# A change to a kernel

A Trainium2 kernel in raw Bass. Each change is traced through the code before it is run; then its result is given, and at the end why.

## The inputs

From the reference program:

~~~python
kernel_name = 'mk_metaformer_d2_conv_nhwc768_r4_f30307'
~~~

The reference program's inputs, by name, type and shape:

~~~text
x: float32 [4, 32, 32, 192]
L0_conv_qkv_w: float32 [576, 192]
L0_conv_qkv_b: float32 [576]
L0_conv_proj_w: float32 [192, 192]
L0_conv_proj_b: float32 [192]
L0_conv_rel_pos_h: float32 [63, 16]
L0_conv_rel_pos_w: float32 [63, 16]
L0_ffn_gate_w: float32 [8, 192]
L0_ffn_gate_bank: float32 [8, 192, 384]
L0_ffn_up_bank: float32 [8, 192, 384]
L0_ffn_down_bank: float32 [8, 384, 192]
L1_conv_qkv_w: float32 [576, 192]
L1_conv_qkv_b: float32 [576]
L1_conv_proj_w: float32 [192, 192]
L1_conv_proj_b: float32 [192]
L1_conv_rel_pos_h: float32 [63, 16]
L1_conv_rel_pos_w: float32 [63, 16]
L1_ffn_ln1_g: float32 [192]
L1_ffn_ln1_b: float32 [192]
L1_ffn_in_w: float32 [576, 192]
L1_ffn_in_b: float32 [576]
L1_ffn_out_w: float32 [192, 192]
L1_ffn_out_b: float32 [192]
L1_ffn_mlp_w1: float32 [192, 768]
L1_ffn_mlp_b1: float32 [768]
L1_ffn_mlp_w2: float32 [768, 192]
L1_ffn_mlp_b2: float32 [192]
L1_ffn_ln2_g: float32 [192]
L1_ffn_ln2_b: float32 [192]
L1_ffn_gate_w: float32 [4, 192]
L1_ffn_gate_b: float32 [4]
L1_ffn_exp_w1: float32 [4, 192, 768]
L1_ffn_exp_b1: float32 [4, 768]
L1_ffn_exp_w2: float32 [4, 768, 192]
L1_ffn_exp_b2: float32 [4, 192]
~~~

## The kernel

This version passes the check below. Parts that the changes do not touch are left out, as marked.

~~~python
from contextlib import ExitStack
import numpy as np
import concourse.bass as bass
from concourse import mybir
F32 = mybir.dt.float32
F16 = mybir.dt.float16
U32 = mybir.dt.uint32
ALU = mybir.AluOpType
ACT = mybir.ActivationFunctionType
AX = mybir.AxisListType
B, SIDE, C, NH, HD = 4, 32, 192, 12, 16
L = SIDE * SIDE
T = B * L
P = 128
TILES = T // P
CHUNK = 512
C0, C1 = P, C - P
GROUPS = 3
GH = NH // GROUPS
GW = GH * HD
KT = L // P
QSIDE = SIDE // 2
# ... lines 23 to 25 left out
HALF, HALVES = C // 2, 2 * B
R_REL = 0
R_QK = 64
R_MAX = 96
R_LOW = 97
R_END = R_LOW + HD
QUARTERS = 4
def ts(i, n):
    return bass.ts(i, n)
class Pool:
# ... lines 36 to 39 left out
    def __exit__(self, *what):
        if what[0] is None:
            nc, sems = self.nc, self.sems
            with nc.Block() as block:
                @block.sync
                def _(sp):
# ... lines 46 to 48 left out
    def sb(self, name, width, dt=F32, parts=P):
        return self.stack.enter_context(self.nc.sbuf_tensor(f"{self.name}_{name}", [parts, width], dt))
    def ps(self, name, width=CHUNK):
        return self.stack.enter_context(self.nc.psum_tensor(f"{self.name}_{name}", [P, width], F32))
    def sem(self, name):
        s = self.stack.enter_context(self.nc.semaphore(f"{self.name}_{name}"))
        self.sems.append(s)
        return s
# ... lines 57 to 63 left out
def layer_norm(nc, name, src, eps, stats, turned_to, ident, gain=None, shift=None, parts=None):
    with Pool(nc, name) as m:
        mean, mdiff, vsum, var, std, rstd = (m.sb(n, TILES) for n in ("mean", "mdiff", "vsum", "var", "std", "rstd"))
        s_chain, s_std = m.sem("chain"), m.sem("std")
        s_norm, s_turned, s_evac = m.sem("norm"), m.sem("turned"), m.sem("evac")
        s_hi, s_lo, s_f32 = m.sem("hi"), m.sem("lo"), m.sem("f32")
        nrm = [m.sb(f"nrm{u}", 4 * C) for u in range(2)]
# ... lines 71 to 73 left out
        with nc.Block() as block:
            @block.vector
            def _(dve):
# ... lines 77 to 103 left out
                if parts is not None:
                    xa_hi, xa_lo, xb = parts
# ... lines 106 to 113 left out
                    dve.wait_ge(s_lo, TILES // 2)
            @block.scalar
            def _(act):
                act.wait_ge(s_chain, VAR)
                act.activation(std[:, :], var[:, :], ACT.Sqrt).then_inc(s_std, 1)
                with act.Fori(0, TILES // 8) as it:
                    for u in range(2):
                        act.wait_ge(s_turned, it * 2 + (u + 3))
                        cols = ts(it * 2 + u, CHUNK)
                        for k, (tile, n) in enumerate(((t0[u], C0), (t1[u], C1))):
                            scale = 1.0 if gain is None else gain[0:n, k:k + 1]
                            bias = 0.0 if shift is None else shift[0:n, k:k + 1]
                            act.activation(turned_to[k][0:n, cols], tile[0:n, :], ACT.Identity,
                                           bias=bias, scale=scale).then_inc(s_f32, 1)
                            if parts is not None:
                                act.activation(parts[2 * k][0:n, cols], tile[0:n, :], ACT.Identity,
                                               bias=bias, scale=scale).then_inc(s_hi, 1)
                        act.wait_ge(s_f32, it * 4 + (2 * u + 2))
                        if parts is not None:
                            act.wait_ge(s_hi, it * 4 + (2 * u + 2))
                        act.sem_inc(s_evac, 2)
            @block.tensor
            def _(pe):
                pe.sem_inc(s_evac, 4)
                with pe.Fori(0, TILES // 8) as it:
                    for u in range(2):
                        pe.wait_ge(s_norm, it * 8 + (4 * u + 4))
                        pe.wait_ge(s_evac, it * 4 + (2 * u + 2))
                        for j in range(4):
                            pe.transpose(t0[u][:, j * P:(j + 1) * P], nrm[u][:, j * C:j * C + C0], ident)
# ... lines 144 to 150 stand in the diff
    CHUNKS = T // CHUNK
# ... lines 152 to 158 stand in the diff
    with Pool(nc, name) as m:
        if rel:
            sent = m.sb("sent", 4 * T, F16)
            rhi, rlo = ([[sent[:, (2 * i + k) * T:(2 * i + k + 1) * T], t[:, k * T:(k + 1) * T]] for k in range(2)]
                        for i, t in enumerate(spare))
            wide = sent[:, :].bitcast(F32)
        else:
            wide = m.sb("wide", 2 * TC * C)[:, :]
        room = [wide[:, k * TC * C:(k + 1) * TC * C] for k in range(2 + (2 * LAG if back else 0))]
        nrm, ring = room[0:2], [room[2 + 2 * r:4 + 2 * r] for r in range(LAG if back else 0)]
        high, low = m.sb("high", GROUPS * T, F16), m.sb("low", GROUPS * T, F16)
# ... lines 170 to 178 stand in the diff
            mean0, rstd0 = m.sb("mean0", TILES), m.sb("rstd0", TILES)
        t0, t1 = m.ps("t0"), m.ps("t1")
# ... lines 181 to 187 stand in the diff
        s_init, s_th, s_tabs = m.sem("init"), m.sem("th"), m.sem("tabs")
        s_add, s_inner, s_stats = m.sem("add"), m.sem("inner"), m.sem("stats")
# ... lines 190 to 196 stand in the diff
            tab = [m.sb(f"tab{k}", REACH, parts=GW) for k in range(2)]
            th = [m.sb(f"th{k}", REACH, F16) for k in range(2)]
# ... lines 199 to 209 stand in the diff
            return slice(b * NH + g * GH, b * NH + (g + 1) * GH)
        def store_qk(queue, b, g, s, done):
            for part, buf in enumerate((high, low)):
                queue.dma_start(scratch["qk"][s, heads_of(b, g), part, :, :],
                                buf[s * GW:(s + 1) * GW, g * T + b * L:g * T + (b + 1) * L]).then_inc(done, 16)
        def store_rel(queue, g, k, b, half, part, bufs):
            rows = scratch["rel"][k, heads_of(b, g), half, part]
            queue.dma_start(rows.rearrange("h r n -> r h n"),
                            bufs[k][g % 2][C1 * half:C1 * (half + 1), b * L:(b + 1) * L]
                            ).then_inc(kept["rel"][k][g], 16)
        with nc.Block() as block:
            @block.sync
            def _(sp):
                if load:
                    for b in range(B):
                        sp.dma_start(src[:, b * KT * C:(b + 1) * KT * C].rearrange("p (t f) -> p t f", t=KT),
                                     load["x"][b * L:(b + 1) * L, :].rearrange("(t p) f -> p t f", p=P)
                                     ).then_inc(s_x[b], 16)
                        if b == 0:
                            sp.dma_start(ident, load["ident"]).then_inc(s_ident, 16)
                sp.dma_start(raw_a[:, 0:2 * C], w["wqk"][0:C0, :]).then_inc(s_w, 16)
                sp.dma_start(raw_a[:, 2 * C:W], w["wv"][0:C0, :]).then_inc(s_w, 16)
                for half in range(2):
# ... lines 233 to 240 stand in the diff
                            sp.dma_start(raw[k][h * HD:(h + 1) * HD, :], w[key]).then_inc(s_tab, 16)
                    sp.dma_start(own[:, :], w["own"]).then_inc(s_tab, 16)
                for b in range(B):
                    for g in range(GROUPS):
                        sp.wait_ge(s_lo, (2 * b + 1) * GROUPS + g + 1)
                        for s in range(2 if rel else 1):
                            store_qk(sp, b, g, s, kept["qk"][g])
                if rel:
                    for g in range(GROUPS):
# ... lines 250 to 255 left out
            def _(pool):
                def gather(c):
                    if c >= LAG:
                        pool.wait_ge(s_add, 2 * TC * (c - LAG + 1))
                    for k in range(2):
                        for j in range(TC):
                            t = c * TC + j
                            pool.indirect_dma_start(
                                ring[c % LAG][k][:, j * C:(j + 1) * C], None, scratch["yd"][:, :],
                                bass.IndirectOffsetOnAxis(back["give"][:, k * TILES + t:k * TILES + t + 1], 0)
                                ).then_inc(back["sems"][c], 16)
                if back:
                    gather(0)
                pool.memset(bl[C1:P, :], 0.0).then_inc(s_zero, 1)
                pool.memset(ones[:, :], 1.0).then_inc(s_zero, 1)
# ... lines 271 to 273 left out
                if load:
                    pool.dma_start(load["ident16"], load["a"]["ident16"]).then_inc(s_const, 16)
                    pool.dma_start(load["iota"], load["a"]["iota"].broadcast_to([P, 8])).then_inc(s_const, 16)
                    for k, key in enumerate(("ln1_g", "ln1_b", "ln2_g", "ln2_b")):
                        pool.dma_start(load["cols"][:, 2 * k:2 * k + 1], load["a"][key][0:C0, :]).then_inc(s_const, 16)
                        pool.dma_start(load["cols"][0:C1, 2 * k + 1:2 * k + 2],
                                       load["a"][key][C0:C, :]).then_inc(s_const, 16)
# ... lines 281 to 284 left out
                if not rel:
                    for b in range(B):
                        for g in range(GROUPS):
                            pool.wait_ge(s_lo, (2 * b + 1) * GROUPS + g + 1)
                            store_qk(pool, b, g, 1, kept["keys"])
            @block.tensor
            def _(pe):
                def turn_over(c):
                    pe.wait_ge(s_norm, TC * (c + 1))
                    if c:
                        pe.wait_ge(s_xlo, 2 * c)
                    for j in range(TC):
                        pe.transpose(t0[:, j * P:(j + 1) * P], nrm[c % 2][:, j * C:j * C + C0], ident)
                        ins = pe.transpose(t1[0:C1, j * P:(j + 1) * P], nrm[c % 2][:, j * C + C0:(j + 1) * C], ident)
                    ins.then_inc(s_turned, 1)
                def turned(c, g):
                    cols, wide, n = slice(c * CHUNK, (c + 1) * CHUNK), slice(g * P, (g + 1) * P), c * GROUPS + g
                    if g == 0:
# ... lines 303 to 308 stand in the diff
                    pe.matmul(bank, ah[:, wide], xa_lo[:, cols], start=False, stop=False)
                    pe.matmul(bank, bh[:, wide], xb[:, cols], start=False, stop=False)
                    pe.matmul(bank, bl[:, wide], xb[:, cols], start=False, stop=False)
                    pe.matmul(bank, cl[:, wide], ones[:, :], start=False, stop=True).then_inc(s_qk, 1)
                def values(t):
                    if t >= 3:
                        pe.wait_ge(s_vt, t - 2)
                    bank, tokens = vp[t % 3][:, 0:C], slice(t * P, (t + 1) * P)
                    pe.matmul(bank, xa_hi[:, tokens], ah[:, 2 * C:W], start=True, stop=False)
# ... lines 318 to 338 stand in the diff
                pe.wait_ge(s_zero, 5)
                pe.wait_ge(s_th, 3)
                pe.wait_ge(s_vt, TILES)
                pe.wait_ge(s_lo, CHUNKS * GROUPS)
                for g in range(GROUPS):
# ... lines 344 to 350 stand in the diff
                                pe.wait_ge(s_rlo, n - 7)
                            for j in range(4):
                                r = 4 * qq + j
                                reach = slice((SIDE - 1 - r) * GH, (2 * SIDE - 1 - r) * GH)
                                wh, wl = th[k][:, reach], tl[k][:, reach]
                                out = row_bank(rp[n % 8], k, j)
                                if k:
                                    both = column_of(by_x[g], r)
                                    pe.matmul(out, wh, both, start=True, stop=False)
# ... lines 360 to 366 left out
            def _(dve):
                half = stats[:, :].rearrange("p (t s) -> p s t", s=6)
                def spread(first, count, center, done):
                    s = slice(first, first + count)
                    dve.tensor_tensor(center[:, s], half[:, 1, s], half[:, 4, s], ALU.add).then_inc(s_mom, 1)
                    dve.tensor_tensor(mdiff[:, s], half[:, 1, s], half[:, 4, s], ALU.subtract).then_inc(s_mom, 1)
# ... lines 373 to 381 left out
                def settle(first, count, center, factor, done):
# ... lines 383 to 394 left out
                    dve.scalar_tensor_tensor(out=away[:, s], in0=center[:, s], scalar=-1.0, in1=factor[:, s],
                                             op0=ALU.mult, op1=ALU.mult).then_inc(s_rstd, 1)
                sets = 1 if hidden else 0
                def prepare(c):
                    if back:
                        dve.wait_ge(back["sems"][c], 16 * 2 * TC)
                        for k in range(2):
                            if k:
                                dve.wait_ge(s_add, 2 * TC * c + TC)
                            for j in range(TC):
                                t = TC * c + j
                                cols = slice(t * C, (t + 1) * C)
                                dve.scalar_tensor_tensor(out=src[:, cols], in0=ring[c % LAG][k][:, j * C:(j + 1) * C],
                                                         scalar=back["top"][:, k * TILES + t:k * TILES + t + 1],
                                                         in1=src[:, cols], op0=ALU.mult, op1=ALU.add).then_inc(s_add, 1)
                        dve.wait_ge(s_add, 2 * TC * (c + 1))
                    if TC * c % SET:
                        return
                    tiles = range(TC * c, TC * c + SET)
                    if load:
                        dve.wait_ge(s_x[c // 2], 16)
                    if hidden:
                        for t in tiles:
                            dve.tensor_scalar(src[:, ts(t, C)], hidden["x"][:, ts(t, C)], mean0[:, t:t + 1],
                                              rstd0[:, t:t + 1], ALU.subtract, ALU.mult).then_inc(s_inner, 1)
                        dve.wait_ge(s_inner, TC * c + SET)
                    for t in tiles:
                        dve.bn_stats(stats[:, ts(t, 6)], src[:, ts(t, C)]).then_inc(s_stats, 1)
                    dve.wait_ge(s_stats, TC * c + SET)
                    spread(TC * c, SET, mean, TC * c // SET + sets)
# ... lines 425 to 439 stand in the diff
                    if hidden:
                        dve.wait_ge(s_f32, 2 * c + 2)
                    upper, under = (t[:, cols] for t in hidden["turned"]) if hidden else (t0[:, :], t1[:, :])
                    dve.tensor_tensor(xa_lo[:, cols], upper, xa_hi[:, cols], ALU.subtract).then_inc(s_xlo, 1)
# ... lines 444 to 462 stand in the diff
                    spread(0, TILES, mean0, 0)
                    settle(0, TILES, mean0, rstd0, 0)
                    dve.wait_ge(s_rstd, 5)
                else:
                    if load:
                        prepare(0)
                dve.wait_ge(s_w, 7 * 16)
                for t in (raw_a, raw_b, raw_c):
                    dve.tensor_scalar(queries_of(t), queries_of(t), float(HD) ** -0.5, None, ALU.mult).then_inc(s_q, 1)
                if not load:
                    prepare(0)
                finish(0)
                dve.wait_ge(s_wh, 4)
                for n, (raws, tops, lows) in enumerate(((raw_a[:, :], ah[:, :], al[:, :]),
                                                        (raw_b[0:C1, :], bh[0:C1, :], bl[0:C1, :]),
# ... lines 478 to 492 stand in the diff
                            dims = [GW, 2 * SIDE - 1, GH]
                            dve.tensor_tensor(tab[k][:, :].rearrange("p (i h) -> p i h", h=GH),
                                              raw[k][:, :].unsqueeze(2).broadcast_to(dims),
                                              own[:, :].unsqueeze(1).broadcast_to(dims), ALU.mult).then_inc(s_init, 1)
                    if rel and c == 3:
                        dve.wait_ge(s_th, 2)
                        for k in range(2):
                            dve.tensor_tensor(tl[k][0:GW, :], tab[k][:, :], th[k][0:GW, :],
                                              ALU.subtract).then_inc(s_tabs, 1)
                if rel:
                    for n in range(GROUPS * 16):
                        u, k, qq = n // 16 % 2, n // 8 % 2, n % 8
                        dve.wait_ge(s_rhi, n + 1)
                        out_of, out, top = rel_views(rp[n % 8], rlo[k][u], rhi[k][u], k, qq)
                        dve.tensor_tensor(out, out_of, top, ALU.subtract).then_inc(s_rlo, 1)
                dve.wait_ge(s_vt, TILES)
            @block.scalar
            def _(act):
                sets = 1 if hidden else 0
                def root(first, count, done):
                    s = slice(first, first + count)
# ... lines 514 to 523 stand in the diff
                    for j in range(TC):
                        t = TC * c + j
                        act.activation(nrm[c % 2][:, j * C:(j + 1) * C], src[:, ts(t, C)], ACT.Identity,
                                       bias=away[:, t:t + 1], scale=rstd[:, t:t + 1]).then_inc(s_norm, 1)
                def high_parts(c):
                    cols = slice(c * CHUNK, (c + 1) * CHUNK)
                    act.wait_ge(s_turned, c + 1)
                    for k, (tile, n, out) in enumerate(((t0, C0, xa_hi), (t1, C1, xb))):
                        if hidden:
                            gain, shift = hidden["gain"][0:n, k:k + 1], hidden["shift"][0:n, k:k + 1]
                            act.activation(hidden["turned"][k][0:n, cols], tile[0:n, :], ACT.Identity, bias=shift,
                                           scale=gain).then_inc(s_f32, 1)
                            act.activation(out[0:n, cols], tile[0:n, :], ACT.Identity, bias=shift,
                                           scale=gain).then_inc(s_xhi, 1)
                        else:
                            act.activation(out[0:n, cols], tile[0:n, :], ACT.Identity).then_inc(s_xhi, 1)
                def high_of(c, g):
                    n = c * GROUPS + g
# ... lines 542 to 555 stand in the diff
                    root(0, SET, 0)
                act.wait_ge(s_q, 3)
                act.activation(ah[:, :], raw_a[:, :], ACT.Identity, scale=W_SCALE).then_inc(s_wh, 1)
                act.activation(bh[:, :], raw_b[:, :], ACT.Identity, scale=W_SCALE).then_inc(s_wh, 1)
# ... lines 560 to 576 stand in the diff
                            act.activation(th[k][0:GW, :], tab[k][:, :], ACT.Identity).then_inc(s_th, 1)
# ... lines 578 to 584 stand in the diff
                        if old_g >= 0:
                            act.wait_ge(s_rhi, old_g * 16 + 8 * old_k + 8)
                        if g == 2:
                            act.wait_ge(kept["rel"][k][0], 256 * (past + 1))
                        for qq in range(8):
                            n = g * 16 + 8 * k + qq
                            act.wait_ge(s_rel, n + 1)
                            out_of, out, _ = rel_views(rp[n % 8], rhi[k][g % 2], rhi[k][g % 2], k, qq)
                            act.activation(out, out_of, ACT.Identity).then_inc(s_rhi, 1)
                            if old_g >= 0:
                                store_rel(act, old_g, old_k, qq // 2, qq % 2, 0, rhi)
                act.wait_ge(s_rhi, GROUPS * 16)
# ... lines 597 to 609 left out
        src = bank[:, :].rearrange("p (b s m) -> p b s m", b=B, s=2)
# ... lines 611 to 613 left out
        src = bank[:, :].rearrange("p (j n y) -> p n y j", j=4, y=QSIDE)
# ... lines 615 to 617 left out
def attention(nc, name, vt, rel, scratch, hot, ident16, by_pool, res, wo, bo, stats=None, room=None, spots=None, spare=None,
              ctx=None, kept=None):
    with Pool(nc, name) as m:
# ... lines 621 to 632 left out
        halves = 2 if rel else 1
        RANK = 64 if rel else 3 * HD
# ... lines 635 to 647 left out
        bias = m.sb("bias", C)
# ... lines 649 to 661 left out
        s_ones = m.sem("ones")
# ... lines 663 to 675 left out
        def queries(h, version, first, count):
            at = (h * versions + version) * L + first
# ... lines 678 to 680 left out
        def load(sp, pair, u):
# ... lines 682 to 744 left out
        for step in range(1, KT + 1):
# ... lines 746 to 755 left out
        def use_bank(pe, pair, pos, item, u, skip=()):
# ... lines 757 to 776 left out
            else:
                n = item[1]
                h, qi, c = n % 2, n // 4, n // 2 % 2
                rows = slice(64 * h, 64 * h + RANK)
# ... lines 781 to 784 left out
        def score(pe, pair, u, h, kt, first=False):
# ... lines 786 to 793 left out
            for c, base in CHUNK_ROWS:
                rows = slice(0, R_END) if rel else slice(base, base + R_END - R_QK)
# ... lines 796 to 872 left out
        def project(pe):
            pe.wait_ge(s_pwl, 1)
            pe.wait_ge(s_e, PAIRS * 16)
            for i in range(TILES // 2):
# ... lines 877 to 885 left out
                for t in range(2 * i, 2 * i + 2):
                    out = bank[:, t % 2 * C:(t % 2 + 1) * C]
                    for j in range(2):
                        at = slice((j * B + b) * L + t % KT * P, (j * B + b) * L + (t % KT + 1) * P)
# ... lines 890 to 913 left out
        def low_last(engine, c):
            cols, at = slice(c * CHUNK, (c + 1) * CHUNK), slice((HALVES - 1) * L + c * CHUNK,
# ... lines 916 to 921 left out
        with nc.Block() as block:
            @block.sync
            def _(sp):
# ... lines 925 to 975 left out
            def _(pool):
# ... lines 977 to 1008 left out
            def _(pe):
# ... lines 1010 to 1025 left out
            def _(dve):
                projected(dve)
                for u in range(RING):
                    ones = vs[u][:, :].rearrange("p (k f) -> p k f", f=32)
# ... lines 1030 to 1113 left out
    def __init__(self, m, xt, w, experts, iota, bias=None, b2=None):
        self.xt, self.w, self.experts, self.bias, self.b2 = xt, w, experts, bias, b2
# ... lines 1116 to 1127 left out
        self.s_l, self.s_copy, self.s_turned = m.sem("logit"), m.sem("lcopy"), m.sem("lturned")
# ... lines 1129 to 1140 left out
        for t, src in zip(self.gw, (self.w[0:C0, :], self.w[C0:C, :])):
# ... lines 1142 to 1248 left out
W_SCALE = 64.0
def feed_forward(nc, name, parts, room, res, blocks, mt, w_up, w_down, ident, gate_bank=None, b_up=None, gate=None,
                 b_down=None, stats=None, final=None):
# ... lines 1252 to 1259 left out
    xa_hi, xa_lo, xb = parts
# ... lines 1261 to 1265 left out
        bl = [m.sb(f"bl{i}", hid, F16) for i in range(nm)]
# ... lines 1267 to 1278 left out
        s_wh, s_wl, s_b, s_zero = m.sem("wh"), m.sem("wl"), m.sem("b"), m.sem("zero")
# ... lines 1280 to 1472 left out
                def finish(chunk):
                    if final is not None:
                        cols = ts(chunk, 4 * C)
                        dve.tensor_tensor(res[:, cols], res[:, cols], final[0][:, cols], ALU.add).then_inc(s_fin, 1)
                    elif stats is not None:
                        for t in range(4):
                            tile = chunk * 4 + t
                            dve.bn_stats(stats[:, ts(tile, 6)], res[:, ts(tile, C)]).then_inc(s_fin, 1)
# ... lines 1481 to 1527 left out
SPAN = 256
I32 = mybir.dt.int32
def routed_experts(nc, name, res, rows, room, wide, stats, eps, ident, a, scratch, sent, back, experts, mt, w_gate,
# ... lines 1531 to 1533 left out
    SLOTS = BLOCKS * SPAN // P
    PAIR = 2 * TILES
# ... lines 1536 to 1539 left out
    RAW = 4 * bw + mt * C
    UNITS = 4
    xn, yd = scratch["xn"], scratch["yd"]
    with Pool(nc, name) as m:
        ah, al, bh, bl = ([m.sb(f"{n}{i}", hid, F16) for i in range(2)] for n in ("ah", "al", "bh", "bl"))
        dh, dl = (m.sb(n, experts * mt * C, F16) for n in ("dh", "dl"))
        spare = [wide[:, r * RAW:(r + 1) * RAW] for r in range(2)] + [m.sb(f"raw{r}", RAW)[:, :] for r in range(2)]
# ... lines 1547 to 1550 left out
        upper, ones = m.sb("upper", P, F16), m.sb("ones", P, F16)
# ... lines 1552 to 1554 left out
        mean, mdiff, vsum, var, std, rstd = (m.sb(n, TILES) for n in ("mean", "mdiff", "vsum", "var", "std", "rstd"))
# ... lines 1556 to 1564 left out
        take = m.sb("take", SLOTS, U32)
# ... lines 1566 to 1570 left out
        at = PAIR * SLOTS
        hh = [half[0][:, at + u * mt * SPAN:at + (u + 1) * mt * SPAN] for u in range(2)]
        hl = [half[0][:, at + (2 + u) * mt * SPAN:at + (3 + u) * mt * SPAN] for u in range(2)]
        at = (PAIR * SLOTS + 1) // 2
        fetched = [room[1][:, at + u * 2 * C:at + (u + 1) * 2 * C] for u in range(AHEAD)]
        done = [rows[:, at + u * 2 * C:at + (u + 1) * 2 * C] for u in range(AHEAD)]
        at = PAIR * P
        rest = wide[:, :].bitcast(F16)
        xhi, xlo, xb = ([rest[:, at + (2 * k + u) * SPAN:at + (2 * k + u + 1) * SPAN] for u in range(2)] for k in range(3))
        at = (at + 6 * SPAN) // 2
# ... lines 1581 to 1585 left out
        turned, units, sums = banks[0:2], banks[2:6], banks[6:8]
# ... lines 1587 to 1589 left out
        s_chain, s_std, s_norm, s_xn = m.sem("chain"), m.sem("std"), m.sem("norm"), m.sem("xn")
# ... lines 1591 to 1593 left out
        s_hi, s_lo, s_tr = m.sem("xhi"), m.sem("xlo"), m.sem("trans")
# ... lines 1595 to 1603 left out
        with nc.Block() as block:
            @block.sync
            def _(sp):
# ... lines 1607 to 1638 left out
            def _(pool):
# ... lines 1640 to 1662 left out
            def _(pe):
# ... lines 1664 to 1760 left out
            def _(act):
                def split_high(blk):
# ... lines 1763 to 1767 left out
                    act.activation(dh[:, blk * mt * C:(blk + 1) * mt * C], raw_d[r], ACT.Identity,
                                   scale=W_SCALE).then_inc(s_wh, 1)
# ... lines 1770 to 1802 left out
                for b in range(BLOCKS):
                    for k in range(mt):
# ... lines 1805 to 1808 left out
                        act.activation(s_buf[n % 2], units[n % UNITS][:, 0:SPAN], ACT.Silu,
                                       scale=1.0 / W_SCALE).then_inc(s_s, 1)
# ... lines 1811 to 1820 left out
            def _(dve):
# ... lines 1822 to 1951 left out
def turn(nc, name, src, parts, ident):
    xa_hi, xa_lo, xb = parts
    with Pool(nc, name) as m:
        t0 = [m.ps(f"t0{u}") for u in range(2)]
        t1 = [m.ps(f"t1{u}") for u in range(2)]
        s_t, s_hi, s_lo = m.sem("turned"), m.sem("hi"), m.sem("lo")
        with nc.Block() as block:
            @block.tensor
            def _(pe):
# ... lines 1961 to 1969 left out
            def _(act):
# ... lines 1971 to 1976 left out
            def _(dve):
# ... lines 1978 to 1983 left out
def build(nc, a, out, stop=99):
    with ExitStack() as ctx:
        def sb(name, width, dt=F32, parts=P):
            return ctx.enter_context(nc.sbuf_tensor(name, [parts, width], dt))
        x = sb("x", TILES * C)
        y = sb("y", TILES * C)
        vt = sb("vt", TILES * C)
        xt = [sb("xt0", T), sb("xt1", T)]
        ident, ident16 = sb("ident", P), sb("ident16", P, F16)
        iota, cols = sb("iota", 8), sb("cols", 8)
        stats = sb("stats", TILES * 6)
        scratch = {
            "qk": nc.dram_tensor("qk_parts", [2, B * NH, 2, HD, L], F16, kind="Internal").ap(),
            "rel": nc.dram_tensor("rel_parts", [2, B * NH, 2, 2, QSIDE, L], F16, kind="Internal").ap(),
            "o": nc.dram_tensor("o_sums", [B * NH // 2, P, CHUNK], F32, kind="Internal").ap(),
            "xn": nc.dram_tensor("normed_rows", [T, C], F32, kind="Internal").ap(),
# ... lines 2000 to 2003 left out
        sent = {k: [ctx.enter_context(nc.semaphore(f"{k}{r}_by_pool")) for r in range(n)] for k, n in (("fetch", 3), ("back", T // CHUNK))}
        back = {"top": sb("top", 2 * TILES), "give": sb("give", 2 * TILES, U32), "sems": sent["back"]}
        kept = {"past": 0, "qk": [ctx.enter_context(nc.semaphore(f"qk{g}_stored")) for g in range(GROUPS)],
                "keys": ctx.enter_context(nc.semaphore("keys_stored")),
                "const": ctx.enter_context(nc.semaphore("const_by_pool")),
                "rel": [[ctx.enter_context(nc.semaphore(f"rel{k}{g}_stored")) for g in range(GROUPS)] for k in range(2)]}
        idn = ident[:, :]
        def thirds(tile):
            wide = tile[:, :].bitcast(F16)
            return [wide[:, T * k:T * (k + 1)] for k in range(3)]
        parts = thirds(vt)
        hidden = [t[:, :].bitcast(F16) for t in xt]
        room = [t[:, 0:T].bitcast(F16) for t in (xt[0], xt[1], y)]
# ... lines 2017 to 2033 stand in the diff
                      hidden={"x": x, "gain": cols[:, 0:2], "shift": cols[:, 2:4], "turned": [t[:, :] for t in xt]})
        stages.append(hidden_qkv)
        stages.append(lambda: attention(nc, "f1att", vt, False, scratch, None, ident16[:, :], by_pool, y, a["f1_wo"], a["f1_bo"],
                                        ctx=[t[0:HALF, :] for t in hidden], kept=kept))
        stages.append(lambda: turn(nc, "f1turn", y, parts, idn))
        stages.append(lambda: feed_forward(nc, "mlp", parts, hidden, y, 1, 6, a["mlp_w1"], a["mlp_w2"], idn, b_up=a["mlp_b1"], b_down=a["mlp_b2"], stats=stats))
        stages.append(lambda: layer_norm(nc, "xm", y, 1e-5, stats, xt, idn, gain=cols[:, 4:6], shift=cols[:, 6:8],
                                         parts=parts))
        stages.append(lambda: feed_forward(nc, "moe", parts, hidden, y, 4, 6, a["exp_w1"], a["exp_w2"], idn, b_up=a["exp_b1"],
                                           gate=dict(xt=xt, w=a["f1_gate"], experts=4, iota=iota[:, :], bias=a["f1_gate_b"],
                                                     b2=a["exp_b2"]), final=(x, out)))
        for s in stages[:stop]:
            s()
def _attn(inputs, l, qkv_w, qkv_b, proj_w, proj_b):
    w, bias = np.asarray(inputs[qkv_w]), np.asarray(inputs[qkv_b])
    q, k, v = w[0:C], w[C:2 * C], w[2 * C:]
    bq, bk = bias[0:C], bias[C:2 * C]
# ... lines 2051 to 2060 stand in the diff
def host_arrays(inputs):
    i = {k: np.asarray(v) for k, v in inputs.items()}
    a = {"x": i["x"].reshape(B, 2, QSIDE, 2, QSIDE, C).transpose(0, 1, 3, 2, 4, 5).reshape(T, C)}
    for l, n in (("c0", "L0_conv"), ("c1", "L1_conv")):
        a.update(_attn(i, l, f"{n}_qkv_w", f"{n}_qkv_b", f"{n}_proj_w", f"{n}_proj_b"))
        a[f"{l}_rel_h"] = i[f"{n}_rel_pos_h"][::-1].T
        a[f"{l}_rel_w"] = i[f"{n}_rel_pos_w"][::-1].T
    a.update(_attn(i, "f1", "L1_ffn_in_w", "L1_ffn_in_b", "L1_ffn_out_w", "L1_ffn_out_b"))
    wide = lambda w: w.transpose(1, 0, 2).reshape(C, -1)
# ... lines 2070 to 2110 left out
~~~

## The check

Each version is built for the chip and then run in the instruction-level simulator with its race detector on. The run must end, and the outputs must be finite and agree with the reference within bounds. A version can fail by a data race, a semaphore race, a deadlock, NaN or inf, wrong values, a read of memory that it has not written, or a refusal by the build. The simulator fills memory that was never written with NaN and refuses most reads of bytes that still belong to an earlier tile.

## Change 1, to the kernel above

~~~diff
--- before.py
+++ after.py
@@ -144,7 +144,7 @@
                             ins = pe.transpose(t1[u][0:C1, j * P:(j + 1) * P],
                                                nrm[u][:, j * C + C0:(j + 1) * C], ident)
                         ins.then_inc(s_turned, 1)
-def front(nc, name, src, eps, stats, parts, ident, vt, w, scratch, kept, spare=None, load=None, back=None, hidden=None):
+def front(nc, name, src, eps, stats, parts, ident, vt, w, scratch, kept, by_x=None, spare=None, load=None, back=None, hidden=None):
     rel = "rel_h" in w
     xa_hi, xa_lo, xb = parts
     W = 3 * C
@@ -152,7 +152,6 @@
     TC = CHUNK // P
     REACH = (2 * SIDE - 1) * GH
     SET = TC if back else 2 * TC
-    by_act = load is None
     LAG = 4
     past = kept["past"]
     kept["past"] += 1
@@ -170,9 +169,8 @@
         raw_a, raw_b = m.sb("rawa", W), m.sb("rawb", W)
         ah, al = m.sb("ah", W, F16), m.sb("al", W, F16)
         bh, bl = m.sb("bh", W, F16), m.sb("bl", W, F16)
-        raw_c, ch, cl = m.sb("rawc", 2 * C, parts=64), m.sb("ch", 2 * C, F16, parts=64), m.sb("cl", 2 * C, F16, parts=64)
+        raw_c, ch, cl = m.sb("rawc", W, parts=64), m.sb("ch", W, F16, parts=64), m.sb("cl", W, F16, parts=64)
         ones = m.sb("ones", CHUNK, F16, parts=64)
-        bv = m.sb("bv", C)
         mean, mdiff, vsum, var, std, rstd, away = (m.sb(n, TILES) for n in
                                                    ("mean", "mdiff", "vsum", "var", "std", "rstd", "away"))
         if hidden:
@@ -181,7 +179,7 @@
         qp = [m.ps(f"qp{u}") for u in range(3)]
         vp = [m.ps(f"vp{u}") for u in range(3)]
         rp = qp + vp + [t0, t1]
-        s_zero, s_w, s_b, s_tab = m.sem("zero"), m.sem("w"), m.sem("b"), m.sem("tab")
+        s_zero, s_w, s_tab = m.sem("zero"), m.sem("w"), m.sem("tab")
         s_ident, s_const = m.sem("ident"), kept["const"]
         s_x = [m.sem(f"x{b}") for b in range(B)]
         s_q, s_wh, s_wl, s_bias = m.sem("q"), m.sem("wh"), m.sem("wl"), m.sem("bias")
@@ -190,7 +188,7 @@
         s_mom, s_var, s_std, s_rstd = m.sem("mom"), m.sem("var"), m.sem("std"), m.sem("rstd")
         s_norm, s_turned, s_f32, s_xhi, s_xlo = (m.sem(n) for n in ("norm", "turned", "f32", "xhi", "xlo"))
         s_qk, s_hi, s_lo, s_v, s_vt = (m.sem(n) for n in ("qk", "hi", "lo", "v", "vt"))
-        s_byx = m.sem("byx")
+        s_byh, s_byl = m.sem("byh"), m.sem("byl")
         s_rel, s_rhi, s_rlo = m.sem("rel"), m.sem("rhi"), m.sem("rlo")
         if rel:
             raw = [m.sb(f"raw{k}", 2 * SIDE - 1, parts=GW) for k in range(2)]
@@ -199,11 +197,16 @@
             tl = [m.sb(f"tl{k}", REACH, F16) for k in range(2)]
             own = m.sb("own", GH, parts=GW)
         vt4 = vt[:, :].rearrange("p (a k f) -> p a k f", a=PAIRS, k=KT)
-        by_x = parts
         def by_columns(t, c):
             return t[:, c * CHUNK:(c + 1) * CHUNK].rearrange("p (s x y) -> p s x y", s=2, x=QSIDE)
         def by_rows(t, c, g):
-            return t[0:GW, at(c, g)].rearrange("p (s y x) -> p s x y", s=2, y=QSIDE)
+            return exchanged(t[0:GW, at(c, g)])
+        def exchanged(t):
+            return t.rearrange("p (s y x) -> p s x y", s=2, y=QSIDE)
+        def values_to(t):
+            return vt4[:, NH // 2 * (t // KT):NH // 2 * (t // KT + 1), t % KT, :]
+        def values_from(t):
+            return vp[t % 3][:, 0:C].rearrange("p (g f) -> p g f", f=2 * HD)
         def at(c, g):
             return slice(g * T + c * CHUNK, g * T + (c + 1) * CHUNK)
         def heads_of(b, g):
@@ -233,8 +236,7 @@
                     rows = slice(C1 * half, C1 * (half + 1))
                     sp.dma_start(raw_b[rows, 0:2 * C], w["wqk"][C0:C, :]).then_inc(s_w, 16)
                     sp.dma_start(raw_b[rows, 2 * C:W], w["wv"][C0:C, :]).then_inc(s_w, 16)
-                sp.dma_start(raw_c[:, :], w["bqk"]).then_inc(s_w, 16)
-                sp.dma_start(bv[:, :], w["bv"].broadcast_to([P, C])).then_inc(s_b, 16)
+                sp.dma_start(raw_c[:, :], w["bias"]).then_inc(s_w, 16)
                 if rel:
                     for k, key in enumerate(("rel_h", "rel_w")):
                         for h in range(GH):
@@ -303,6 +305,8 @@
                         pe.wait_ge(s_xlo, 2 * c + 2)
                     if n >= 3:
                         pe.wait_ge(s_lo, n - 2)
+                        if rel:
+                            pe.wait_ge(s_byh, n - 2)
                     bank = qp[n % 3][:, :]
                     pe.matmul(bank, ah[:, wide], xa_hi[:, cols], start=True, stop=False)
                     pe.matmul(bank, al[:, wide], xa_hi[:, cols], start=False, stop=False)
@@ -318,21 +322,24 @@
                     pe.matmul(bank, xa_hi[:, tokens], al[:, 2 * C:W], start=False, stop=False)
                     pe.matmul(bank, xa_lo[:, tokens], ah[:, 2 * C:W], start=False, stop=False)
                     pe.matmul(bank, xb[:, tokens], bh[:, 2 * C:W], start=False, stop=False)
-                    pe.matmul(bank, xb[:, tokens], bl[:, 2 * C:W], start=False, stop=True).then_inc(s_v, 1)
+                    pe.matmul(bank, xb[:, tokens], bl[:, 2 * C:W], start=False, stop=False)
+                    pe.matmul(bank, ones[:, 0:P], cl[:, 2 * C:W], start=False, stop=True).then_inc(s_v, 1)
                 if load:
                     pe.wait_ge(s_ident, 16)
-                for c in range(CHUNKS + 1):
-                    if c == 1:
+                for step in range(1, CHUNKS + 2):
+                    c = step - 2
+                    if c == 0:
                         pe.wait_ge(s_wl, 3)
                         pe.wait_ge(s_wh, 4)
                         pe.wait_ge(s_zero, 2)
-                    if c < CHUNKS:
-                        turn_over(c)
-                    if c:
+                    if c >= 0:
                         for g in range(GROUPS):
-                            turned(c - 1, g)
-                            values(TC * (c - 1) + g)
-                        values(TC * (c - 1) + GROUPS)
+                            turned(c, g)
+                            values(TC * c + g)
+                    if step <= CHUNKS:
+                        turn_over(step - 1)
+                    if c >= 0:
+                        values(TC * c + GROUPS)
                 if not rel:
                     return
                 pe.wait_ge(s_tabs, 2)
@@ -344,7 +351,8 @@
                     top, rest = high[:, g * T:(g + 1) * T], low[:, g * T:(g + 1) * T]
                     for k in range(2):
                         if k and g == 0:
-                            pe.wait_ge(s_byx, 2 * CHUNKS * GROUPS)
+                            pe.wait_ge(s_byh, CHUNKS * GROUPS)
+                            pe.wait_ge(s_byl, CHUNKS * GROUPS)
                         for qq in range(8):
                             n = g * 16 + 8 * k + qq
                             if n >= 8:
@@ -425,15 +433,6 @@
                 def finish(c):
                     if TC * c % SET == 0:
                         settle(TC * c, SET, mean, rstd, TC * c // SET + sets)
-                    if by_act:
-                        return
-                    dve.wait_ge(s_rstd, 5 * (TC * c // SET + sets + 1))
-                    if c >= 2:
-                        dve.wait_ge(s_turned, c - 1)
-                    for j in range(TC):
-                        t = TC * c + j
-                        dve.tensor_scalar(nrm[c % 2][:, j * C:(j + 1) * C], src[:, ts(t, C)], mean[:, t:t + 1],
-                                          rstd[:, t:t + 1], ALU.subtract, ALU.mult).then_inc(s_norm, 1)
                 def low_parts(c):
                     cols = slice(c * CHUNK, (c + 1) * CHUNK)
                     dve.wait_ge(s_xhi, 2 * c + 2)
@@ -444,19 +443,19 @@
                     dve.tensor_tensor(xb[C1:P, cols], under[0:C1, :], xb[0:C1, cols], ALU.subtract).then_inc(s_xlo, 1)
                 def take(c):
                     for j in range(TC):
-                        t = TC * c + j
-                        b, kt = t // KT, t % KT
                         if j < GROUPS:
                             n, cols = c * GROUPS + j, at(c, j)
                             dve.wait_ge(s_hi, n + 1)
                             dve.scalar_tensor_tensor(out=low[:, cols], in0=qp[n % 3][:, :], scalar=1.0 / W_SCALE,
                                                      in1=high[:, cols], op0=ALU.mult, op1=ALU.subtract).then_inc(s_lo, 1)
-                        dve.wait_ge(s_v, t + 1)
-                        dve.scalar_tensor_tensor(out=vt4[:, NH // 2 * b:NH // 2 * (b + 1), kt, :],
-                                                 in0=vp[t % 3][:, 0:C].rearrange("p (g f) -> p g f", f=2 * HD),
-                                                 scalar=1.0 / W_SCALE,
-                                                 in1=bv[:, :].rearrange("p (g f) -> p g f", f=2 * HD),
-                                                 op0=ALU.mult, op1=ALU.add).then_inc(s_vt, 1)
+                        if not back:
+                            t = TC * c + j
+                            dve.wait_ge(s_v, t + 1)
+                            dve.tensor_scalar(values_to(t), values_from(t), 1.0 / W_SCALE, None, ALU.mult).then_inc(s_vt, 1)
+                        if rel and j:
+                            n = c * GROUPS + j - 1
+                            dve.wait_ge(s_lo, n + 1)
+                            dve.tensor_copy(by_columns(by_x[j - 1][GW:P, :], c), by_rows(low, c, j - 1)).then_inc(s_byl, 1)
                 def queries_of(t):
                     return t[:, 0:2 * C].rearrange("p (g s f) -> p g s f", g=GROUPS, s=2)[:, :, 0, :]
                 if hidden:
@@ -478,15 +477,15 @@
                                                         (raw_c[32:64, :], ch[32:64, :], cl[32:64, :]))):
                     dve.scalar_tensor_tensor(out=lows, in0=raws, scalar=W_SCALE, in1=tops, op0=ALU.mult,
                                              op1=ALU.subtract).then_inc(s_wl, 1)
-                dve.wait_ge(s_b, 16)
-                for c in range(CHUNKS + 1):
-                    if c < CHUNKS:
-                        low_parts(c)
-                    if c + 1 < CHUNKS:
-                        prepare(c + 1)
-                        finish(c + 1)
-                    if c:
-                        take(c - 1)
+                for step in range(1, CHUNKS + 2):
+                    c = step - 1
+                    if step > 1:
+                        take(step - 2)
+                    if step <= CHUNKS:
+                        low_parts(step - 1)
+                    if step < CHUNKS:
+                        prepare(step)
+                        finish(step)
                     if rel and c == 1:
                         dve.wait_ge(s_tab, 9 * 16)
                         for k in range(2):
@@ -514,10 +513,6 @@
                     act.wait_ge(s_var, done + 1)
                     act.activation(std[:, s], var[:, s], ACT.Sqrt).then_inc(s_std, 1)
                 def normalize(c):
-                    if TC * c % SET == 0:
-                        root(TC * c, SET, TC * c // SET + sets)
-                    if not by_act:
-                        return
                     act.wait_ge(s_rstd, 5 * (TC * c // SET + sets + 1))
                     if c >= 2:
                         act.wait_ge(s_turned, c - 1)
@@ -542,14 +537,9 @@
                     act.wait_ge(s_qk, n + 1)
                     act.activation(high[:, at(c, g)], qp[n % 3][:, :], ACT.Identity,
                                    scale=1.0 / W_SCALE).then_inc(s_hi, 1)
-                def by_column(c):
-                    act.wait_ge(s_v, TC * (c + 1))
-                    act.wait_ge(s_lo, GROUPS * (c + 1))
-                    act.wait_ge(s_hi, GROUPS * (c + 1))
-                    for g in range(GROUPS):
-                        for rows, buf in ((slice(0, GW), high), (slice(GW, P), low)):
-                            act.activation(by_columns(by_x[g][rows, :], c), by_rows(buf, c, g),
-                                           ACT.Identity).then_inc(s_byx, 1)
+                    if rel:
+                        act.activation(by_columns(by_x[g][0:GW, :], c), exchanged(qp[n % 3][0:GW, :]), ACT.Identity,
+                                       scale=1.0 / W_SCALE).then_inc(s_byh, 1)
                 if hidden:
                     root(0, TILES, 0)
                 if load:
@@ -560,17 +550,22 @@
                 act.activation(ch[:, :], raw_c[:, :], ACT.Identity, scale=W_SCALE).then_inc(s_wh, 1)
                 act.activation(cl[0:32, :], raw_c[0:32, :], ACT.Identity, scale=W_SCALE).then_inc(s_wh, 1)
                 if not load:
-                    normalize(0)
-                for c in range(CHUNKS + 1):
-                    if c < CHUNKS:
-                        high_parts(c)
-                    if rel and c > 1:
-                        by_column(c - 2)
-                    if c + 1 < CHUNKS:
-                        normalize(c + 1)
-                    if c:
+                    root(0, SET, sets)
+                for step in range(1, CHUNKS + 2):
+                    c = step - 2
+                    if c >= 0:
                         for g in range(GROUPS):
-                            high_of(c - 1, g)
+                            high_of(c, g)
+                    if step <= CHUNKS:
+                        normalize(step - 1)
+                        high_parts(step - 1)
+                    if c >= 0 and back:
+                        for t in range(TC * c, TC * (c + 1)):
+                            act.wait_ge(s_v, t + 1)
+                            act.activation(values_to(t), values_from(t), ACT.Identity,
+                                           scale=1.0 / W_SCALE).then_inc(s_vt, 1)
+                    if step < CHUNKS and TC * step % SET == 0:
+                        root(TC * step, SET, TC * step // SET + sets)
                     if rel and c == 2:
                         act.wait_ge(s_init, 2)
                         for k in range(2):
@@ -578,7 +573,6 @@
                         act.activation(th[1][GW:P, :], tab[1][:, :], ACT.Identity).then_inc(s_th, 1)
                 if not rel:
                     return
-                by_column(CHUNKS - 1)
                 for g in range(GROUPS):
                     for k in range(2):
                         old_g, old_k = (g, 0) if k else (g - 1, 1)
@@ -2017,17 +2011,18 @@
         stages = []
         first = {"x": a["x"], "ident": a["ident"], "a": a, "ident16": ident16[:, :], "iota": iota[:, :], "cols": cols}
         def conv(l, load=None, back=None):
-            w = {k: a[f"{l}_{k}"] for k in ("wqk", "bqk", "wv", "bv", "rel_h", "rel_w")}
+            w = {k: a[f"{l}_{k}"] for k in ("wqk", "wv", "bias", "rel_h", "rel_w")}
             w["own"] = a["own"]
-            stages.append(lambda: front(nc, l + "qkv", x, 1e-6, stats, thirds(y), idn, vt, w, scratch, kept, spare=hidden,
-                                        load=load, back=back))
+            halves = [t[:, k * T:(k + 1) * T] for t in hidden for k in range(2)]
+            stages.append(lambda: front(nc, l + "qkv", x, 1e-6, stats, halves[0:3], idn, vt, w, scratch, kept,
+                                        by_x=thirds(y), spare=hidden, load=load, back=back))
             stages.append(lambda: attention(nc, l + "att", vt, True, scratch, a["hot"], ident16[:, :], by_pool, x, a[f"{l}_wo"],
                                             a[f"{l}_bo"], stats, room, a["spots"], spare=y[:, T:T + 2 * L], kept=kept))
         conv("c0", load=first)
         stages.append(lambda: routed_experts(nc, "f0", x, y, xt, vt, stats, 1e-5, idn, a, scratch, sent, back, 8, 3,
                                              a["f0_gate"], a["f0_bank"], a["f0_up"], a["f0_down"]))
         conv("c1", back=back)
-        w1 = {k: a[f"f1_{k}"] for k in ("wqk", "bqk", "wv", "bv")}
+        w1 = {k: a[f"f1_{k}"] for k in ("wqk", "wv", "bias")}
         def hidden_qkv():
             with nc.sbuf_tensor("f1_parts", [P, TILES * C], F32) as wide:
                 front(nc, "f1qkv", y, 1e-5, stats, thirds(wide), idn, vt, w1, scratch, kept,
@@ -2051,10 +2046,9 @@
     groups = [slice(GW * g, GW * (g + 1)) for g in range(GROUPS)]
     return {
         f"{l}_wqk": np.concatenate([np.concatenate([q[s], k[s]]) for s in groups]).T,
-        f"{l}_bqk": np.concatenate([np.pad(np.concatenate([np.concatenate([bq[s], bk[s]]) for s in groups])[None],
-                                           ((0, 31), (0, 0)))] * 2),
+        f"{l}_bias": np.concatenate([np.pad(np.concatenate([np.concatenate([bq[s], bk[s]]) for s in groups] +
+                                                           [bias[2 * C:]])[None], ((0, 31), (0, 0)))] * 2),
         f"{l}_wv": v.T,
-        f"{l}_bv": bias[2 * C:][None],
         f"{l}_wo": np.asarray(inputs[proj_w]).T,
         f"{l}_bo": np.asarray(inputs[proj_b])[None],
     }
~~~

### Trace

1. Diff in order:
 - `front` gains `by_x`; `by_act` goes.
 - `raw_c`, `ch`, `cl` widen from 2C to W=576; `bv` and `s_b` go.
 - `s_byx` splits into `s_byh` and `s_byl`.
 - Views `exchanged`, `values_to`, `values_from` appear.
 - SP loads `w["bias"]`.
 - `turned` waits on `s_byh`; `values` gains a bias matmul.
 - The PE loop puts `turned` before `turn_over`.
 - The rel phase waits on both new semaphores.
 - DVE loses its normalize; `take` scales values only if not `back`, and copies low query rows into `by_x`.
 - ACT writes the high rows of `by_x` from `qp`, takes the values if `back`, and calls `root` at the end of a step.
 - `build` puts `parts` in halves of `xt` and `by_x` in `y`; the host makes `bias`.

2. Host bias shape. Groups give 2C=384, plus `bias[2 * C:]` gives 576. The pad makes 32 rows and `* 2` makes 64. `raw_c` is [64, 576], so the DMA fits. Bias values sit in rows 0 and 32. `s_w` gets 2 + 4 + 1 = 7 DMAs against `wait_ge(s_w, 7 * 16)`: equal.

3. Value bias. `cl[0:32]` is 64·bias in fp16, and DVE writes `cl[32:64]` as the remainder. `ones[:, 0:P]` by `cl[:, 2 * C:W]` contracts 64 rows, output [128,192], giving 64·(high+low); the later 1/W_SCALE undoes it. `queries_of` touches only `[:, 0:2*C]`, so the value bias is not scaled by HD^-0.5. PE waits for `s_wl` 3, `s_wh` 4, `s_zero` 2 before this. The start/stop flags keep one group: the former last matmul is now `stop=False`. Correct.

4. Space in a conv front, bytes per partition.
 - Persistent: x, y, vt 73728; xt 32768; ident and ident16 768; iota and cols 64; stats 768; top and give 512. Sum 108608.
 - Front: sent 32768; high and low 49152; rawa and rawb 4608; ah, al, bh, bl 4608; rawc, ch, cl 4608; ones 1024; seven statistics 896; raw 504; tab 2016; th and tl 2016; own 16. Sum 102216.
 - Total 210824 against about 208 KiB, leaving about 2000. The net growth is 2304 − 768 − 768 = 768. The printed buffers fit.

5. Aliasing of `parts`. `halves[0:3]` are h0a, h0b, h1a. `rhi[0][1]`=h0a, `rhi[1][1]`=h0b, `rlo[0][1]`=h1a, so the rel phase overwrites them from n=16. ACT first waits `s_rel` n+1, incremented by a PE matmul after every `turned` and `values`; matmuls complete in program order, as the Trainium skill's TensorE page says. DVE waits on `s_rhi` after that. DVE's own readers of `xa_hi` ended before `s_lo` 24, which PE awaited. For `by_x`, `thirds(y)` holds 12288 fp16 = 3T, disjoint from `xt`. Ordered.

6. Does the new order lock in c0 (SET=8)? Step 1: ACT normalizes 0 after `s_rstd` 5, PE turns over 0, ACT makes high parts, DVE low parts (`s_xlo` 2). Step 2: PE runs `turned(0,0..2)` and `values(0..2)`, then `turn_over(1)` needs `s_norm` 8 and `s_xlo` 2. ACT reaches `normalize(1)` after `high_of(0,2)`, which needs only `s_qk` 3. `values(3)` needs `s_vt` 1, given by DVE at j=0. DVE at j=3 needs `s_v` 4, then `low_parts(1)` needs `s_xhi` 4 from ACT, then finishes set 1 with `root(8, 8, 1)`, which ACT reaches after `high_parts(1)`. No cycle.

7. Middle and last trips. Step 3: `turned(1,0)` needs `s_xlo` 4, `s_lo` 1, `s_byh` 1; `normalize(2)` needs `s_rstd` 10, supplied in step 2. Step 9: PE does `turned(7,·)`, `values(28..31)`; ACT does `high_of(7,·)`; DVE does `take(7)`. There is no `turn_over` or `root`.

8. c1 (`back`, SET=4). In step 2 `values(3)` waits `s_vt` 1, which ACT gives after `high_parts(1)`; that needs `s_turned` 2, issued before `values(3)`. ACT at t=3 then gets `s_v` 4. `root(4,4,1)` comes at the end of ACT step 1, where DVE's `finish(1)` needs it. In step 3, `values(4..6)` need `s_vt` up to 4, all given in step 2. No cycle.

9. Tables. DVE makes `tab` at step 2; ACT awaits `s_init` 2 at step 4; DVE awaits `s_th` 2 at step 4, after `root(16,…)` served `finish(4)` in c0. ACT's table work follows that root. This terminates.

10. The removed DVE normalize carried the waits on `s_rstd` and `s_turned` c-1. ACT's copy has both. `away` is written in `settle` at its body level with the `s_rstd` increment, so c0 also has it. For `load`, `root(0, SET, 0)` stays; otherwise `root(0, SET, sets)` replaces the root inside `normalize(0)`. ACT reads of `src` follow DVE's `s_x` wait through `s_rstd`.

11. `by_x` values. ACT writes partitions 0:64 from `qp` with the scale used for `high`, so the fp16 values match. DVE copies `low` rows 0:64 to 64:128 at j=1..3 for g=0..2, after `wait_ge(s_lo, n + 1)`. Each semaphore gets 24, as PE awaits before k=1. The copy has one SBUF input, so quadrants of two inputs do not arise.

12. Reuse of `qp[n % 3]`: `wait_ge(s_lo, n - 2)` and, with rel, `wait_ge(s_byh, n - 2)` cover both readers before the `start=True` matmul.

13. Do ACT and DVE meet in one bank? `high_of` increments `s_hi` on its first activation, then reads `qp[n%3][0:64]` again. DVE's `take` waits only on `s_hi` n+1 and reads the same bank. Nothing orders these two reads. The Trainium skill's PSUM page says ScalarE-read with VectorE-read on one bank and quadrant raises `PSUM_COLLISION` on the chip. Neither access writes, so the bytes have no conflict of values. Whether the simulator's detector counts read against read is not settled by the printed lines. This stays open and is the main risk.

14. Forecast: semaphores, shapes, aliasing and space all close. The riskiest new access is the second `qp` read; against PE's overwrite it is closed by `pe.wait_ge(s_byh, n - 2)`, and against DVE it is only a read pair. Passing is likelier, with a bank conflict as the alternative.

Verdict before the run: it passes the check (chance of passing: 70 in 100).

### Result

The version failed with a data race.

~~~text
PsumBankConflict: PSUM bank conflict (core 0): DVE READ(c0qkv_qp0) and the earlier Activation READ(c0qkv_qp0) both use PSUM bank 2, partitions 0-31, and nothing orders them: the earlier instruction is Activation instruction #13 and engine DVE is only synchronized with Activation instructions through #12.
Prior Instruction I-1660 : ACT Activation out=[dt.float16@y_set:[[12288, 64], [1, 512]]] in=[dt.float32@c0qkv_qp0_set:[[512, 64], [256, 2], [1, 16], [16, 16]], 0, 0.015625, 0] func=ActivationFunctionType.Identity  update:S[c0qkv_byh]++1
Current Instruction I-1274 : DVE TensorScalarPtr wait:S[c0qkv_hi]>=1 out=[dt.float16@c0qkv_low_set:[[12288, 128], [1, 512]]] in=[dt.float32@c0qkv_qp0_set:[[512, 128], [1, 512]], 0.015625, dt.float16@c0qkv_high_set:[[12288, 128], [1, 512]]] op0=AluOpType.mult reverse0=False op1=AluOpType.subtract reverse1=False apply_transpose=False is_tensor_scalar_addr=False is_scalar_tensor_tensor=True is_tensor_tensor_scan=False negate_second_output=False  update:S[c0qkv_lo]++1
~~~

## Trying a fix

Step 13 found it: the ACT read of `c0qkv_qp0` that updates `c0qkv_byh` is instruction #13, while DVE's `c0qkv_hi` wait reaches only #12. A `s_byh` wait in `take` also orders that read before `s_lo`, which guards PE's rel-phase reuse of `rp`.

~~~diff
--- before.py
+++ after.py
@@ -447,4 +447,6 @@
                             n, cols = c * GROUPS + j, at(c, j)
                             dve.wait_ge(s_hi, n + 1)
+                            if rel:
+                                dve.wait_ge(s_byh, n + 1)
                             dve.scalar_tensor_tensor(out=low[:, cols], in0=qp[n % 3][:, :], scalar=1.0 / W_SCALE,
                                                      in1=high[:, cols], op0=ALU.mult, op1=ALU.subtract).then_inc(s_lo, 1)
~~~

ACT raises `s_byh` once for each `n`, directly after the read, so the wait for `n + 1` orders both ACT reads before DVE's. ACT needs nothing from DVE between its two activations, so no cycle appears. The `s_lo` wait before the rel phase then also covers the last `s_byh` reads. No space is added. The remaining risk is a later fault in c1 or the hidden front that this early stop concealed. Chance of passing: 84 in 100.

The patched version passed the check.

The pass confirms that `dve.wait_ge(s_byh, n + 1)` closes the reported pair and that no later fault in c1 or the hidden front was concealed from this check. The patch cures the fault and leaves the direct write of `by_x` from `qp` in place. The run does not test separately the claim about PE's reuse of `rp`; that rests on the printed waits. It settles nothing about a chip.

## Why change 1 failed

The Trainium skill's PSUM page decides the case: two engines may not use one bank and quadrant at once, reads against reads included. Before the change, `by_column` read only the SBUF buffers `high` and `low`, so one `s_hi` covered ACT's only read of the bank. A chip would be harmed too where the reads overlap: colliding readers mostly get wrong data.

On a chip. This kernel was not run there.

The trace in hindsight. Step 13 found the exact pair and the rule that forbids it, but left open whether the detector counts two reads. The message shows that it does. Step 14 is false where it says that the semaphores all close and plays the pair down as "only a read pair", and its forecast of a pass was wrong.

Step 12 is right for `turned`, but step 14 stretched that cover to every PE overwrite. The rel phase reuses `qp` through `rp`, and its k=0 matmuls come before the `s_byh` wait under `if k and g == 0`. In c0 the last `turned` waits only for `s_byh` 21, and `s_lo` 24 vouches for ACT only up to the `high` read of n=23. Its second read, of `qp[2]`, was therefore not ordered before the rel matmul with n=2. In the patched version `s_lo` 24 covers it too. In c1 ACT's `s_vt` increments already did. No run reported this second pair.

In step 4 the totals 108608 + 102216 = 210824, leaving about 2000 of about 208 KiB, and the net growth of 768 stand, but the terms of the growth are wrong: `raw_c`, `ch` and `cl` grow by 768 + 384 + 384 = 1536, and `bv` frees 768. The seven `s_w` loads and the 24 increments each of `s_byh` and `s_byl` hold.

To carry over. When a change adds a second PSUM read after the instruction that signals another engine, check that engine's wait against the last read of the bank. Two engines reading one bank and quadrant need an order just as a write and a read do. Then check every later phase that reuses the bank.
